# A change to a kernel

A Trainium2 kernel in Tile. Each change is traced through the code before it is run; then its result is given, and at the end why.

## The inputs

The reference program's inputs, by name, type and shape:

~~~text
x: float32 [2708, 256]
adj: float32 [2708, 2708]
L0_gnn_weight: float32 [512, 256]
L0_gnn_bias: float32 [256]
L1_gnn_W1: float32 [64, 256]
L1_gnn_W2: float32 [64, 64]
L1_gnn_W3: float32 [64, 256]
L1_gnn_U1: float32 [2, 256, 256]
L1_gnn_U2: float32 [2, 256, 256]
L1_gnn_ln_g: float32 [256]
L1_gnn_ln_b: float32 [256]
~~~

## The kernel

This version passes the check below. Parts that the changes do not touch are left out, as marked.

~~~python
import math
from contextlib import ExitStack
import concourse.bass as bass
import concourse.tile as tile
from concourse import mybir
from concourse.masks import make_identity
from concourse._compat import with_exitstack
FP = mybir.dt.float32
I32 = mybir.dt.int32
AF = mybir.ActivationFunctionType
ALU = mybir.AluOpType
AX = mybir.AxisListType
PSUM = bass.MemoryType.PSUM
DRAM = bass.MemoryType.DRAM
TOP_P = 0.9
LN_EPS = 1e-5
P = 128
CH = 512
SEG = 170
NS = 16
SEG2 = 136
NS2 = 20
TOP1 = 64
TOP2 = 48
WS = 5
GUESS = 2.76141059
STEPS = ((0.93339875, 14.44678062, 82.55022771), (0.98700001, 8.00991560, 128.06811957))
FEW = 20.0
TOP_S = 0.8999
TIE_EPS = 1.5e-5
KS = 7
CAP = 160
CPAD = 162
CW, CC = 126, 9
def chunks(N):
    return [(a, min(N, a + CH)) for a in range(0, N, CH)]
class Common:
    pass
@with_exitstack
def gnn_two_layer_kernel(ctx: ExitStack, tc: tile.TileContext, N, xT_d, x_d, adj_d, w0_d, b0_d,
                         w1_d, w2_d, w3_d, u1_d, u2_d, g_d, b_d, out_d):
    nc = tc.nc
    D = x_d.shape[1]
    DA = w1_d.shape[1]
    NB = (N + P - 1) // P
    DC = D // P
    assert N % 2 == 0 and NB % 2 == 0 and N * 2.0 ** -15 < 0.09 and DC == 2 and DA == 64
    assert SEG * (NS - 1) + 8 <= N <= SEG * NS == SEG2 * NS2 and N >= SEG2 * (NS2 - 1) + 8
    assert NB == 3 * KS + 1 and KS * CPAD == CW * CC and CAP % 8 == 0 and N < NB * P
    CHS = chunks(N)
    KH = NB // 2
    def rows(t):
        return min(P, N - t * P)
    const = ctx.enter_context(tc.tile_pool(name="const", bufs=1))
    dram = ctx.enter_context(tc.tile_pool(name="dram", bufs=1, space=DRAM))
    ctx.enter_context(tc.manual_schedule())
    c = Common()
    c.N, c.D, c.DA, c.NB, c.DC, c.KH, c.CHS, c.rows = N, D, DA, NB, DC, KH, CHS, rows
    c.adj_d, c.out_d = adj_d, out_d
    c.x1_d = dram.tile([N, D], FP, name="x1_d")
    c.x1b_d = dram.tile([N, D], FP, name="x1b_d")
    c.za_d = dram.tile([N, D], FP, name="za_d")
    c.list_d = dram.tile([NB, CW, CC], I32, name="list_d")
    c.adjc_d = dram.tile([NB, CW, CC * P], FP, name="adjc_d")
    c.yf_d = dram.tile([P, NB, D], FP, name="yf_d")
    c.v_d = dram.tile([P, NB, D], FP, name="v_d")
    c.spill = dram.tile([N, 2 * D], FP, name="spill")
    c.ident = const.tile([P, P], FP, name="ident")
    c.eps = const.tile([P, 1], FP, name="eps")
    c.w1 = const.tile([P, DC, DA], FP, name="w1")
    c.w3 = const.tile([P, DC, DA], FP, name="w3")
    c.w2 = const.tile([DA, DA], FP, name="w2")
    c.u1 = const.tile([P, DC, 2, D], FP, name="u1")
    c.u2 = const.tile([P, DC, 2, D], FP, name="u2")
    c.gb = const.tile([P, 2, D], FP, name="gb")
    c.rinv = const.tile([P, NB], FP, name="rinv")
    NF = 6 * NB + 2
    flags = const.tile([P, NF], FP, name="flags")
    fint = const.tile([1, 1], I32, name="fint")
    fast = ExitStack()
    with fast:
        fast_path(fast, tc, c, flags, fint, xT_d, x_d, w0_d, b0_d, w1_d, w2_d, w3_d, u1_d, u2_d, g_d, b_d)
    again = nc.values_load(fint[0:1, 0:1], min_val=0, max_val=P * NF,
                           skip_runtime_bounds_check_because="a count of 0/1 flags")
    with tc.If(again > 0):
        with ExitStack() as gen:
            general_path(gen, tc, c)
def ln_stats(nc, small, eps, h, p):
    st = small.tile([P, 6], FP, tag="bst", name="bst")
    nc.vector.bn_stats(st[:p], h[:p])
    mv = small.tile([P, 2], FP, tag="bmv", name="bmv", bufs=6)
    nc.vector.bn_aggr(mv[:p], st[:p])
    sd = small.tile([P, 1], FP, tag="bsd", name="bsd", bufs=6)
    nc.scalar.activation(sd[:p], mv[:p, 1:2], AF.Sqrt, bias=eps[:p], scale=1.0)
    return mv, sd
def ln_apply(nc, dst, h, p, mv, sd):
    nc.vector.reciprocal(sd[:p], sd[:p])
    nc.vector.tensor_scalar(dst, h[:p], mv[:p, 0:1], sd[:p], op0=ALU.subtract, op1=ALU.mult)
def fast_path(ctx, tc, c, flags, fint, xT_d, x_d, w0_d, b0_d, w1_d, w2_d, w3_d, u1_d, u2_d, g_d, b_d):
    nc = tc.nc
    N, D, DA, NB, DC, KH, CHS, rows = c.N, c.D, c.DA, c.NB, c.DC, c.KH, c.CHS, c.rows
    ident = c.ident
    adj_d, out_d, x1_d, za_d = c.adj_d, c.out_d, c.x1_d, c.za_d
    NW = SEG * NS
    NF = flags.shape[1]
    big = ctx.enter_context(tc.tile_pool(name="big", bufs=1))
    adjp = ctx.enter_context(tc.tile_pool(name="adjp", bufs=3))
    work = ctx.enter_context(tc.tile_pool(name="work", bufs=2))
    small = ctx.enter_context(tc.tile_pool(name="small", bufs=4))
    ps = ctx.enter_context(tc.tile_pool(name="ps", bufs=2, space=PSUM))
    def ps_lg():
        return ps.tile([P, 2, CH], FP, tag="lg", name="lg", bufs=1)
    def ps_tr():
        return ps.tile([P, 4, P], FP, tag="tr", name="tr")
    def ps_acc():
        return ps.tile([P, CH], FP, tag="acc", name="acc")
    def ps_misc():
        return ps.tile([P, CH], FP, tag="misc", name="misc")
    es = [big.tile([P, NW], FP, tag=f"E{i}", name=f"e{i}") for i in range(4)]
    for e in es:
        nc.gpsimd.memset(e[:, N:], 0.0)
    w0 = es[0][:, :2 * DC * D].rearrange("p (c e) -> p c e", e=D)
# ... lines 123 to 127 left out
    xT = big.tile([P, DC, N], FP, tag="Y", name="xT")
    xT_v = xT_d.rearrange("(c p) n -> p c n", p=P)
    for a, b in [(0, P), (P, CH)] + CHS[1:]:
        nc.sync.dma_start(out=xT[:, :, a:b], in_=xT_v[:, :, a:b])
    make_identity(nc, ident)
    nc.gpsimd.memset(c.eps, LN_EPS)
    nc.scalar.dma_start(out=b0, in_=b0_d[None, :].to_broadcast([P, D]))
# ... lines 135 to 143 left out
    fcol = small.tile([P, 1], FP, tag="fcol", name="fcol", bufs=1)
    onec = small.tile([P, 1], FP, tag="onec", name="onec", bufs=1)
    nc.gpsimd.memset(onec, 1.0)
    rinv = c.rinv
    x1 = big.tile([P, NB, D], FP, tag="x1", name="x1")
    adj_of = {}
    def adj_load(m, h):
        a = adjp.tile([P, KH, P], FP, tag="adj", name="adj_t")
        nc.sync.dma_start(out=a, in_=adj_d[m, :, h * KH:(h + 1) * KH, :])
        adj_of.setdefault(m, []).append(a)
    def adj_product(acc, m, y, n, stop):
        p = rows(m)
        halves = adj_of.pop(m)
        for k in range(NB):
            kw = rows(k)
            nc.tensor.matmul(acc[:p, :n], lhsT=halves[k // KH][:kw, k % KH, :p], rhs=y[:kw, k, :n],
                             start=k == 0, stop=stop and k == NB - 1)
    LAST = NB * P * NB - 1
    room = es[3]
    names = room[:, :NB * (NB - 1)].rearrange("p (m c) -> p m c", c=NB - 1)
    at = NB * (NB - 1)
    ramp = room[:, at:at + NB]
    some = room[:, at + NB:at + 2 * NB]
    first_room = room[:, at + 2 * NB:at + 2 * NB + 3 * P + 2 * CPAD]
    zero = room[:P - rows(NB - 1), 2 * P * 8:2 * P * 8 + D]
    nc.gpsimd.iota(ramp, pattern=[[-1, NB]], base=LAST, channel_multiplier=-NB,
                   allow_small_or_imprecise_dtypes=True)
    nc.gpsimd.memset(zero, 0.0)
    for y_d in (c.yf_d, c.v_d):
        nc.gpsimd.dma_start(out=y_d[rows(NB - 1):, NB - 1, :], in_=zero)
    ix = small.tile([P, NB, CC], I32, tag="ix", name="ix", bufs=1)
    def name_columns(m):
        for h in range(2):
            nc.vector.tensor_reduce(some[:, h * KH:(h + 1) * KH], adj_of[m][h], AX.X, ALU.max,
                                    apply_absolute_value=True)
        nc.vector.tensor_scalar(some, some, 0.0, None, op0=ALU.not_equal)
        for a, b, o in ((0, m, 0), (m + 1, NB, -1)):
            if a < b:
                nc.vector.scalar_tensor_tensor(names[:, m, a + o:b + o], ramp[:, a:b], -float(m * P * NB),
                                               some[:, a:b], op0=ALU.add, op1=ALU.mult)
    class Lists:
        def __init__(self, a, b, flag, room):
            self.a, self.b, self.n, self.flag = a, b, KS * (b - a), flag
            self.row = room[:, :3 * P]
            self.top = room[:, 3 * P:3 * P + CPAD]
            self.int = room[:, 3 * P + CPAD:3 * P + 2 * CPAD].bitcast(I32)
        def turn(self):
            n = self.n
            parts = names[:, self.a:self.b, :].rearrange("p m (s j) -> p (m s) j", j=3)
            tr = ps_tr()
            for j in range(3):
                nc.tensor.transpose(tr[:n, j, :], parts[:, :, j], ident)
            nc.scalar.copy(self.row[:n].rearrange("q (j p) -> q j p", j=3), tr[:n, :3, :])
            nc.vector.memset(self.top[:n, CAP:], 0.0)
        def take(self, i0, i1):
            n = self.n
            for i in range(i0, i1):
                t8 = self.top[:n, 8 * i:8 * i + 8]
                nc.vector.max(t8, self.row[:n])
                nc.vector.match_replace(self.row[:n], t8, self.row[:n], 0.0)
        def end(self):
            n, a, b = self.n, self.a, self.b
            nc.vector.tensor_reduce(self.row[:n, 1:2], self.row[:n], AX.X, ALU.max)
            nc.vector.tensor_scalar(self.flag[:n], self.row[:n, 1:2], 0.0, None, op0=ALU.is_gt)
            nc.vector.tensor_scalar(self.int[:n], self.top[:n], -1.0, float(LAST), op0=ALU.mult, op1=ALU.add)
            flat = c.list_d.rearrange("m p c -> (m p c)")[a * CW * CC:b * CW * CC]
            nc.gpsimd.dma_start(out=flat.rearrange("(r k) -> r k", k=CPAD), in_=self.int[:n])
            nc.gpsimd.dma_start(out=ix[:CW, a:b, :], in_=c.list_d[a:b].rearrange("m p c -> p m c"))
    adj_rows = adj_d.rearrange("m p k i -> (m p k) i")
    staged = {}
    def adj_gather(m):
        a = adjp.tile([P, KH, P], FP, tag="adj", name="adj_t")
        for i in range(CC):
            nc.gpsimd.indirect_dma_start(out=a[:CW, i, :], out_offset=None, in_=adj_rows,
                                         in_offset=bass.IndirectOffsetOnAxis(ap=ix[:CW, m, i:i + 1], axis=0))
        nc.gpsimd.tensor_scalar(ix[:CW, m, :], ix[:CW, m, :], m * P * NB, P * NB - 1, op0=ALU.subtract, op1=ALU.min)
        staged[m] = a
    def adj_store(m):
        nc.sync.dma_start(out=c.adjc_d[m], in_=staged.pop(m)[:CW, :CC, :].rearrange("p c i -> p (c i)"))
    adj_load(0, 0)
    adj_load(0, 1)
    y0 = big.tile([P, NB, D + 1], FP, tag="V", name="y0")
    nc.gpsimd.memset(y0[:, :, D:D + 1], 1.0)
    for t in range(NB):
        p = rows(t)
        py = ps_misc()
        for j in range(DC):
            nc.tensor.matmul(py[:p, :D], lhsT=xT[:, j, t * P:t * P + p], rhs=w0[:, DC + j, :],
                             start=j == 0, stop=j == DC - 1)
        if t % 2:
            nc.scalar.copy(y0[:p, t, :D], py[:p, :D])
        else:
            nc.vector.tensor_copy(y0[:p, t, :D], py[:p, :D])
    q = big.tile([P, N], FP, tag="Q", name="q")
    keys = [big.tile([P, (len(CHS) + 1) // 2, CH], FP, tag=f"K{s}", name=f"k{s}") for s in range(2)]
    wqq = small.tile([P, DC, 2, DA], FP, tag="wqq", name="wqq", bufs=1)
    for j in range(DC):
        tr = ps_tr()
        nc.tensor.transpose(tr[:DA, 0, :], c.w1[:, j, :], ident)
        nc.scalar.copy(w1n[:, j, :], tr[:DA, 0, :])
        pq = ps_misc()
        nc.tensor.matmul(pq[:, :DA], lhsT=w1n[:, j, :], rhs=c.w2, start=True, stop=True)
        for h in range(2):
            nc.scalar.copy(wqq[:, j, h, :], pq[:, :DA])
    def qk_project(s, a, b, src):
        n, i, h = b - a, a // CH // 2, a // CH % 2
        pq = ps_misc()
        for j in range(DC):
            nc.tensor.matmul(pq[:, :n], lhsT=wqq[:, j].rearrange("p h a -> p (h a)"), rhs=src(j),
                             start=j == 0, stop=j == DC - 1)
        o = slice(DA * h, DA * h + DA)
        pk = pq[:, CH - n:] if n <= CH // 2 else ps_misc()
        for j in range(DC):
            nc.tensor.matmul(pk[o, :n], lhsT=c.w3[:, j, :], rhs=src(j), start=j == 0, stop=j == DC - 1)
        nc.scalar.copy(q[:, a:b], pq[:, :n])
        nc.scalar.copy(keys[s][o, i, a % CH:a % CH + n], pk[o, :n])
    x1T = big.tile([P, DC, N], FP, tag="B", name="x1T")
    def x1_transpose(t):
        p = rows(t)
        tr = ps_tr()
        for j in range(DC):
            nc.tensor.transpose(tr[:, j, :p], x1[:p, t, j * P:(j + 1) * P], ident[:p, :p])
        nc.scalar.copy(x1T[:, :, t * P:t * P + p], tr[:, :DC, :p])
    def x1_qk(i):
        a, b = CHS[i]
        qk_project(0, a, b, lambda j: x1T[:, j, a:b])
    CB = CH // P
    ML = 16
    lists = Lists(0, ML, flags[:, NF - 2:NF - 1], first_room)
    for m in range(NB):
        p = rows(m)
        xt = work.tile([P, D], FP, tag="in", name="xt", bufs=3)
        nc.scalar.dma_start(out=xt[:p], in_=x_d[m * P:m * P + p, :])
        acc = ps_acc()
        name_columns(m)
        adj_product(acc, m, y0, D + 1, False)
        if m + 1 < NB:
            adj_load(m + 1, 0)
            adj_load(m + 1, 1)
        for j in range(DC):
            nc.tensor.matmul(acc[:p, :D], lhsT=xT[:, j, m * P:m * P + p], rhs=w0[:, j, :],
                             start=False, stop=j == DC - 1)
        if m:
            x1_transpose(m - 1)
        if m == ML:
            lists.turn()
        if m >= CB and m % CB == 0:
            x1_qk(m // CB - 1)
        h = work.tile([P, D], FP, tag="mid", name="h")
        nc.vector.tensor_add(h[:p], acc[:p, :D], b0[:p])
        nc.vector.scalar_tensor_tensor(h[:p], h[:p], 0.0, xt[:p], op0=ALU.max, op1=ALU.add)
        nc.vector.tensor_scalar(rinv[:p, m:m + 1], acc[:p, D:D + 1], 1.0, None, op0=ALU.add)
        mv, sd = ln_stats(nc, small, c.eps, h, p)
        nc.vector.reciprocal(rinv[:p, m:m + 1], rinv[:p, m:m + 1])
        ln_apply(nc, x1[:p, m, :], h, p, mv, sd)
        nc.sync.dma_start(out=x1_d[m * P:m * P + p, :], in_=x1[:p, m, :])
        xb = work.tile([P, D], FP, tag="x1b", name="xb")
        nc.vector.tensor_add(xb[:p], x1[:p, m, :], c.gb[:p, 1, :])
        nc.sync.dma_start(out=c.x1b_d[m * P:m * P + p, :], in_=xb[:p])
        if m >= ML:
            i = m - ML
            lists.take(CAP // 8 * i // (NB - ML), CAP // 8 * (i + 1) // (NB - ML))
    lists.end()
    lists = Lists(ML, NB, flags[:, NF - 1:], adjp.tile([P, KH, P], FP, tag="adj", name="adj_t").rearrange("p k i -> p (k i)"))
# ... lines 308 to 310 left out
    NL = (len(CHS) + 1) // 2
    def logits(s, t, i):
        p = rows(t)
        lg = ps_lg()
        cs = CHS[2 * i:2 * i + 2]
        for h, (a, b) in enumerate(cs):
            o = slice(DA * h, DA * h + DA)
            nc.tensor.matmul(lg[:p, h, :b - a], lhsT=q[o, t * P:t * P + p], rhs=keys[s][o, i, :b - a],
                             start=True, stop=True)
        a, b = cs[0][0], cs[-1][1]
        return lg.rearrange("p h n -> p (h n)")[:p, :b - a], a, b
    def logits1(t, i):
        lg, a, b = logits(0, t, i)
        nc.scalar.copy(es[t % 4][:rows(t), a:b], lg)
    NG = (NB + 3) // 4
    before = []
    def turn(t, g, y, acc, e):
# ... lines 328 to 330 left out
        for k in ks:
            kw = rows(k)
            nc.tensor.transpose(tr[:kw, k % 4, :p], e[:p, k * P:k * P + kw], ident[:p, :p])
        wT = work.tile([P, 4, P], FP, tag="wT", name="wT")
        full = sum(rows(k) == P for k in ks)
        nc.scalar.copy(wT[:, :full, :p], tr[:, :full, :p])
        if full < len(ks):
            kw = rows(ks[full])
            nc.scalar.copy(wT[:kw, full, :p], tr[:kw, full, :p])
        before.append((p, ks, wT, y, acc))
    def products(keep):
        if len(before) > keep:
            p, ks, wT, y, acc = before.pop(0)
            for k in ks:
                kw = rows(k)
                nc.tensor.matmul(acc[:p, :D], lhsT=wT[:kw, k % 4, :p], rhs=y[:kw, k, :],
                                 start=k == 0, stop=k == NB - 1)
    def seg_max(dst, src, p, step, width):
        for i in range(NS):
            w = min(width, N - SEG * i) if step == SEG else width
            nc.vector.max(dst[:p, i * 8:(i + 1) * 8], src[:p, i * step:i * step + w])
    def put_in_order(dst, n, cand, p):
        spare = small.tile([P, NS2 * 8], FP, tag="spare", name="spare", bufs=1)[:, :cand.shape[1]]
        src = cand
        for i in range(0, n, 8):
            nc.vector.max(dst[:p, i:i + 8], src[:p])
            if i + 8 < n:
                nc.vector.match_replace(spare[:p], dst[:p, i:i + 8], src[:p], -3.0e38)
                src = spare
    st1 = {}
    def extract1(t):
        p = rows(t)
        e = es[t % 4]
        cand = small.tile([P, NS2 * 8], FP, tag="cand", name="cand", bufs=2)[:, :NS * 8]
        seg_max(cand, e, p, SEG, SEG)
        cv = cand.rearrange("p (s k) -> p s k", k=8)
        nmax = small.tile([P, 1], FP, tag="nmax", name="nmax", bufs=3)
        nc.vector.tensor_reduce(nmax[:p], cv[:p, :, 0], AX.X, ALU.max, negate=True)
        srt = small.tile([P, TOP1 + 1], FP, tag="srt", name="srt", bufs=3)
        nc.vector.tensor_reduce(srt[:p, TOP1:], cv[:p, :, 7], AX.X, ALU.max)
        put_in_order(srt, TOP1, cand, p)
        st1[t] = (nmax, srt)
    def exps1(t):
        p = rows(t)
        e = es[t % 4]
        nmax, srt = st1[t]
        z = small.tile([P, 2], FP, tag="z1", name="z1", bufs=3)
        st1[t] = (srt, z)
        h = 11 * P
        def part(i):
            if i == 0:
                nc.scalar.activation(srt[:p], srt[:p], AF.Exp, bias=nmax[:p], scale=1.0)
            a, b = ((0, h), (h, N))[i]
            nc.scalar.activation(e[:p, a:b], e[:p, a:b], AF.Exp, bias=nmax[:p], scale=1.0,
                                 accum_out=z[:p, i:i + 1])
        return part
    def finish1(t):
        p = rows(t)
        e = es[t % 4]
        srt, z = st1.pop(t)
        s = srt[:p, :TOP1]
        sc = small.tile([P, 3 + 2 * WS], FP, tag="sc", name="sc", bufs=3)
        top, mass, tot, fm = (sc[:p, i:i + 1] for i in range(4))
        x = small.tile([P, TOP1 + 1], FP, tag="xs", name="xs", bufs=1)
        q = small.tile([P, TOP1], FP, tag="qs", name="qs", bufs=1)
# ... lines 396 to 399 left out
        th = small.tile([P, 1], FP, tag="th", name="th", bufs=3)
# ... lines 401 to 408 left out
        ra = small.tile([P, 1], FP, tag="ra", name="ra")
        nc.vector.reciprocal(ra[:p], tot)
        return ra
    yf = big.tile([P, NB, D], FP, tag="Y", name="yf")
    v = big.tile([P, NB, D], FP, tag="V", name="v")
    def u1_project(t):
        p = rows(t)
        pz = ps_acc()
        for j in range(DC):
            nc.tensor.matmul(pz[:p], lhsT=x1T[:, j, t * P:t * P + p],
                             rhs=c.u1[:, j].rearrange("p s e -> p (s e)"), start=j == 0, stop=j == DC - 1)
        nc.scalar.copy(v[:p, t, :], pz[:p, :D])
        nc.scalar.copy(yf[:p, t, :], pz[:p, D:])
        nc.sync.dma_start(out=c.yf_d[:p, t, :], in_=yf[:p, t, :])
    def u1_add(t):
        p = rows(t)
        nc.vector.scalar_tensor_tensor(v[:p, t, :], yf[:p, t, :], rinv[:p, t:t + 1], v[:p, t, :],
                                       op0=ALU.mult, op1=ALU.add)
    ya = big.tile([P, NB, D], FP, tag="B", name="ya")
    def step1_out(t, acc, ra):
        p = rows(t)
        xaT = work.tile([P, DC, P], FP, tag="xaT", name="xaT")
        xa = work.tile([P, D], FP, tag="in", name="xa", bufs=3)
        def scale():
            nc.scalar.activation(xa[:p], acc[:p, :D], AF.Copy, scale=ra[:p])
        def turn_out():
            tr = ps_tr()
            for j in range(DC):
                nc.tensor.transpose(tr[:, j, :p], xa[:p, j * P:(j + 1) * P], ident[:p, :p])
            nc.scalar.copy(xaT[:, :, :p], tr[:, :DC, :p])
        def project():
            qk_project(1, t * P, t * P + p, lambda j: xaT[:, j, :p])
            pz = ps_misc()
            for j in range(DC):
                nc.tensor.matmul(pz[:p], lhsT=xaT[:, j, :p], rhs=c.u2[:, j].rearrange("p s e -> p (s e)"),
                                 start=j == 0, stop=j == DC - 1)
            nc.scalar.copy(ya[:p, t, :], pz[:p, D:])
            za = work.tile([P, D], FP, tag="mid", name="za")
            nc.vector.tensor_add(za[:p], pz[:p, :D], x1[:p, t, :])
            nc.sync.dma_start(out=za_d[t * P:t * P + p, :], in_=za[:p])
        return scale, turn_out, project
    r_queue = [(s, m) for s in range(2) for m in range(NB)]
    r_now = []
    r_in, y_in = {}, {}
    arrived, loads, held = {}, {}, {}
    later = []
    ready = []
    def y_load(s, m):
        y = yg[:, m % 2]
        rows_d = (c.yf_d, c.v_d)[s].rearrange("p k d -> (p k) d")
        for i in range(CC):
            nc.gpsimd.indirect_dma_start(out=y[:CW, i, :], out_offset=None, in_=rows_d,
                                         in_offset=bass.IndirectOffsetOnAxis(ap=ix[:CW, m, i:i + 1], axis=0))
        y_in[s, m] = y
    def r_load(s, m):
        a = adjp.tile([P, KH, P], FP, tag="adj", name="adj_t")
        nc.sync.dma_start(out=a[:CW, :CC, :].rearrange("p c i -> p (c i)"), in_=c.adjc_d[m])
        nc.sync.dma_start(out=a[:rows(m), CC, :], in_=adj_d[m, :rows(m), m, :])
        if (s, m) not in y_in:
            y_load(s, m)
        y = y_in.pop((s, m))
        if s == 0:
            nc.sync.dma_start(out=y[:rows(m), CC, :], in_=c.yf_d[:rows(m), m, :])
        r_in[s, m] = a, y
    def r_units(n):
        for _ in range(n):
            s, m = r_queue[0]
            p = rows(m)
            if not r_now:
                r_now[:] = [ps_misc(), 0]
                if m + 1 < NB:
                    r_load(s, m + 1)
            acc, k = r_now
            a, y = r_in[s, m]
            kw = CW if k < CC else p
            rhs = v[:p, m, :] if s and k == CC else y[:kw, k, :]
            nc.tensor.matmul(acc[:p, :D], lhsT=a[:kw, k, :p], rhs=rhs, start=k == 0, stop=k == CC)
            r_now[1] += 1
            if k == CC:
                r_now.clear()
                r_queue.pop(0)
                r_in.pop((s, m))
                base = za_load(m) if s else None
                later.append(lambda s=s, m=m, acc=acc, base=base: r_out(s, m, acc, base))
    def za_load(m):
        if loads.get(m):
            loads[m] = 2
            return None
        loads[m] = 1
        base = work.tile([P, D], FP, tag="in", name="base", bufs=3)
        nc.sync.dma_start(out=base[:rows(m)], in_=za_d[m * P:m * P + rows(m), :])
        return base
    def r_out(s, m, acc, base):
        p = rows(m)
        if s == 0:
            nc.vector.scalar_tensor_tensor(v[:p, m, :], acc[:p, :D], rinv[:p, m:m + 1], v[:p, m, :],
                                           op0=ALU.mult, op1=ALU.add)
            nc.sync.dma_start(out=c.v_d[:p, m, :], in_=v[:p, m, :])
            if m == NB - 1:
                r_load(1, 0)
        else:
            tmp = work.tile([P, D], FP, tag="mid", name="rtmp")
            nc.vector.tensor_add(tmp[:p], acc[:p, :D], v[:p, m, :])
            arrive(m, base, tmp, rinv[:p, m:m + 1])
    def arrive(m, base, part, scale):
        p = rows(m)
        if base is None:
            h = base = held.pop(m)
        else:
            h = work.tile([P, D], FP, tag="h", name="h", bufs=5)
        nc.vector.scalar_tensor_tensor(h[:p], part[:p, :D], scale, base[:p], op0=ALU.mult, op1=ALU.add)
        if m in arrived:
            ready.append((m, h))
            return
        arrived[m] = True
        if loads.pop(m) == 2:
            held[m] = h
        else:
            nc.sync.dma_start(out=za_d[m * P:m * P + p, :], in_=h[:p])
    def e2(t):
        return es[(t + 2) % 4]
    HC = 2 * CH
    F = N / HC
    halfn = small.tile([P, 1], FP, tag="halfn", name="halfn", bufs=1)
    nc.gpsimd.memset(halfn, N / 2)
    ranks = small.tile([P, 8], FP, tag="ranks", name="ranks", bufs=1)
    nc.gpsimd.iota(ranks, pattern=[[1, 8]], base=0, channel_multiplier=0, allow_small_or_imprecise_dtypes=True)
    bulk = small.tile([P, 5, NB], FP, tag="bulk", name="bulk", bufs=1)
    nc.gpsimd.memset(bulk[:, :3, :], 1.0)
    nc.gpsimd.memset(bulk[:, 3:, :], 0.0)
    class Block:
        def __init__(self, t):
            self.t, self.p = t, rows(t)
            self.all = small.tile([P, 18], FP, tag="st2", name="st2", bufs=4)
            names = "z0 z1 z2 rz nz roots half relu sign n kept m d g l0 l1 u0 u1".split()
            for i, n in enumerate(names):
                setattr(self, n, self.all[:self.p, i:i + 1])
            self.l, self.u = (self.l0, self.l1), (self.u0, self.u1)
            self.z = bulk[:self.p, 0, t:t + 1]
            self.nmax = small.tile([P, 1], FP, tag="nmax", name="nmax", bufs=3)[:self.p]
    def shift(b, lg):
        nc.vector.tensor_reduce(b.nmax, lg[:, :P], AX.X, ALU.max, negate=True)
        nc.vector.tensor_scalar(b.half, b.nmax, 0.5, math.log(F * GUESS ** 0.5), op0=ALU.mult, op1=ALU.add)
    def exps2(b, i, lg, a, c_):
        nc.scalar.activation(e2(b.t)[:b.p, a:c_], lg, AF.Exp, bias=b.nmax, scale=1.0,
                             accum_out=b.all[:b.p, i:i + 1])
        if i == 0:
            nc.scalar.activation(e2(b.t)[:b.p, HC:2 * HC], lg, AF.Exp, bias=b.half, scale=0.5, accum_out=b.roots)
    def begin_search(b):
        nc.vector.tensor_reduce(b.z, b.all[:b.p, :NL], AX.X, ALU.add)
        nc.vector.reciprocal(b.rz, b.z)
        nc.vector.tensor_scalar(b.nz, b.z, -1.0, None, op0=ALU.mult)
        nc.vector.tensor_scalar(b.l0, b.roots, b.roots, b.rz, op0=ALU.mult, op1=ALU.mult)
    n_u = 0
    def begin1(t, n):
        nonlocal n_u
        for i in range(NL):
            logits1(t, i)
            for _ in range(n):
                u1_project(n_u)
                n_u += 1
# ... lines 570 to 578 left out
    part = exps1(1)
    part(0), part(1)
    for t in range(n_u, NB):
        u1_project(t)
    extract1(2)
    ends = None
    blocks = {}
    for t in range(NB):
        if t == NB - 3:
            yg = big.tile([P, 2, CC + 1, D], FP, tag="Y", name="yg")
        acc = ps_acc()
        part = exps1(t + 2) if t + 2 < NB else None
        b = None
        if t >= NB - 3:
            b = blocks[t - (NB - 3)] = Block(t - (NB - 3))
        ra_next = finish1(t + 1) if t + 1 < NB else None
        for g in range(NG):
            turn(t, g, x1, acc, es[t % 4])
            if ends and 1 <= g <= 3:
                ends[g - 1]()
            if g < NL and t + 3 < NB:
                logits1(t + 3, g)
            if b and g in (0, 2):
                lg = logits(1, b.t, g // 2)
                if g == 0:
                    shift(b, lg[0])
            if b and g in (1, 3):
                exps2(b, g // 2, *lg)
            if part and g in (3, 4):
                part(g - 3)
            products(1)
            if g == 4 and NB - 3 <= t < NB - 1:
                y_load(0, t - (NB - 3))
            if g == 0 and t > 1:
                adj_store(t - 2)
            if g == 2:
                for k in range(2 * t, min(NB, 2 * t + 2)):
                    u1_add(k)
                if t + 3 < NB:
                    extract1(t + 3)
                if t < 9:
                    lists.take(2 * t + 2, 2 * t + 4)
                if t == 8:
                    lists.end()
            if g == 3:
                adj_gather(t)
        ends = step1_out(t, acc, ra)
        ra = ra_next
    products(0)
    for m in sorted(staged):
        adj_store(m)
    r_load(0, 0)
    for f in ends:
        f()
    tile1 = big.tile([P, 2 * NW], FP, tag="x1", name="w")
    w = tile1[:, :NW]
    scr = tile1[:, NW:]
    def try_act(b, k, part):
        e = e2(b.t)[:b.p, :N]
        if part == 0:
            nc.scalar.activation(scr[:b.p, :N], e, AF.Relu, bias=b.nz, scale=b.l[k], accum_out=b.relu)
            return
        if part == 1:
            nc.scalar.activation(scr[:b.p, :N], e, AF.Sign, bias=b.nz, scale=b.l[k], accum_out=b.sign)
            return
        if part == 2:
            nc.scalar.activation(b.n, b.sign, AF.Identity, bias=halfn[:b.p], scale=0.5)
            return
        nc.scalar.activation(b.u[k], b.relu, AF.Identity, bias=b.n, scale=b.rz)
        if k == 0:
# ... lines 649 to 651 left out
    def level(b, l):
        nc.vector.reciprocal(b.d, l)
        nc.vector.tensor_scalar(b.d, b.d, b.z, None, op0=ALU.mult)
    def try_dve(b, k):
        e = e2(b.t)[:b.p, :N]
        level(b, b.l[k])
        nc.vector.scalar_tensor_tensor(w[:b.p, :N], e, b.d, e, op0=ALU.is_ge, op1=ALU.mult, accum_out=b.m)
        nc.vector.tensor_scalar(b.u[k], b.m, b.rz, b.l[k], op0=ALU.mult, op1=ALU.mult)
        if k == 0:
            keep, slope, down = STEPS[0]
            nc.vector.tensor_scalar(b.kept, b.l0, keep + TOP_P * slope, -down, op0=ALU.mult, op1=ALU.add)
            nc.vector.scalar_tensor_tensor(b.l1, b.u0, -slope, b.kept, op0=ALU.mult, op1=ALU.add)
    def last_level(b):
        keep, slope, down = STEPS[1]
        nc.vector.scalar_tensor_tensor(b.g, b.l1, TOP_P, b.u1, op0=ALU.mult, op1=ALU.subtract)
        nc.vector.tensor_scalar(b.kept, b.l1, keep, -down, op0=ALU.mult, op1=ALU.add)
        nc.vector.tensor_scalar(b.n, b.n, b.g, FEW, op0=ALU.add, op1=ALU.is_gt)
        nc.vector.scalar_tensor_tensor(b.kept, b.g, slope, b.kept, op0=ALU.mult, op1=ALU.add)
        nc.vector.scalar_tensor_tensor(b.g, b.l1, TOP_S, b.u1, op0=ALU.mult, op1=ALU.is_gt)
        nc.vector.tensor_scalar(b.kept, b.kept, b.n, 1.0e-20, op0=ALU.mult, op1=ALU.max)
        nc.vector.scalar_tensor_tensor(b.kept, b.g, b.l1, b.kept, op0=ALU.mult, op1=ALU.max)
        level(b, b.kept)
    ras = {}
    def finish2(b):
        t, p = b.t, b.p
        sc = small.tile([P, 3 + 2 * WS], FP, tag="sc", name="sc", bufs=3)
# ... lines 678 to 682 left out
        cand = small.tile([P, NS2 * 8], FP, tag="cand", name="cand", bufs=2)
# ... lines 684 to 688 left out
        srt = small.tile([P, TOP1 + 1], FP, tag="srt", name="srt", bufs=3)
# ... lines 690 to 692 left out
        x = small.tile([P, TOP1 + 1], FP, tag="xs", name="xs", bufs=1)
        q_ = small.tile([P, TOP1], FP, tag="qs", name="qs", bufs=1)[:p, :TOP2]
# ... lines 695 to 701 left out
        eq = small.tile([P, NS2 * 8], FP, tag="spare", name="eq", bufs=1)
        part = small.tile([P, WS, 8], FP, tag="part", name="part", bufs=1)
# ... lines 704 to 710 left out
        nc.vector.tensor_scalar(part[:p], part[:p], th, None, op0=ALU.mult)
        nc.vector.tensor_reduce(most, num, AX.X, ALU.max)
        W = NW // WS
        for i in range(WS):
# ... lines 715 to 719 left out
        ra = small.tile([P, 1], FP, tag="ra", name="ra")
# ... lines 721 to 723 left out
    class Final:
        def __init__(self, t, h):
            self.t, self.h, self.p = t, h, rows(t)
        def load(self):
            t, p = self.t, self.p
            self.x1 = work.tile([P, D], FP, tag="x1b", name="x1b", bufs=2)
            nc.sync.dma_start(out=self.x1[:p], in_=c.x1b_d[t * P:t * P + p, :])
        def stats(self):
            p = self.p
            st = small.tile([P, 6], FP, tag="bst", name="bst")
            nc.vector.bn_stats(st[:p], self.h[:p])
            self.mv = small.tile([P, 2], FP, tag="bmv", name="bmv", bufs=6)
            nc.vector.bn_aggr(self.mv[:p], st[:p])
        def root(self):
            p = self.p
            self.sd = small.tile([P, 1], FP, tag="bsd", name="bsd", bufs=6)
            nc.scalar.activation(self.sd[:p], self.mv[:p, 1:2], AF.Sqrt, bias=c.eps[:p], scale=1.0)
        def middle(self):
            h, p, x1b, sd, mv = self.h, self.p, self.x1, self.sd, self.mv
            nc.vector.reciprocal(sd[:p], sd[:p])
            nc.vector.scalar_tensor_tensor(h[:p], h[:p], mv[:p, 0:1], c.gb[:p, 0, :],
                                           op0=ALU.subtract, op1=ALU.mult)
            nc.vector.scalar_tensor_tensor(h[:p], h[:p], sd[:p], x1b[:p], op0=ALU.mult, op1=ALU.add)
            self.stats()
        def end(self):
            t, p = self.t, self.p
            o = work.tile([P, D], FP, tag="mid", name="o")
            ln_apply(nc, o[:p], self.h, p, self.mv, self.sd)
            nc.sync.dma_start(out=out_d[t * P:t * P + p, :], in_=o[:p])
    def final_slot(i):
        if i == 2:
            while ready and len(finals) < 2:
                finals.append(Final(*ready.pop(0)))
        stages = {2: ["load"], 3: ["stats"], 4: ["root", "middle"], 5: ["root"], 0: ["end"]}
        for n in stages.get(i, []):
            for f in finals:
                getattr(f, n)()
        if i == 0:
            finals.clear()
    accs = {}
    each = NB * (CC + 1)
    first = 2 * (CC + 1)
    units = {p: (each - first) * (p + 1) // 11 - (each - first) * p // 11 for p in range(11)}
    units.update({p: each * (p - 11) // 11 - each * (p - 12) // 11 for p in range(12, 23)})
    assert first + sum(units.values()) == 2 * each
    b0, b1, b2 = (blocks[t] for t in range(3))
    for b in (b0, b1, b2):
        exps2(b, 2, *logits(1, b.t, 2))
        r_units(3)
        if b is b2:
# ... lines 774 to 777 left out
    lg = logits(1, 3, 0)
    r_units(first - 9)
    try_act(b0, 1, 1)
    try_act(b0, 1, 2)
    for per in range(NB + 1):
        n_r = units.get(per, 0)
        b_act = blocks.get(per + 1)
        b_dve = blocks.get(per)
        t_mul = per - 1 if per else None
        if per:
            accs[t_mul] = ps_acc()
        masks = None
        b_exp = None
        if per and per + 2 < NB:
            b_exp = blocks[per + 2] = Block(per + 2)
        for g in range(NG):
            n = n_r * (g + 1) // NG - n_r * g // NG
            now, later[:] = later[:], []
            if g == 0:
                if b_exp:
                    shift(b_exp, lg[0])
                r_units(n)
            if per:
                turn(t_mul, g, ya, accs[t_mul], e2(t_mul))
            if b_exp and g in (1, 3):
                lg = logits(1, b_exp.t, (g + 1) // 2)
            if g == NG - 1 and 3 < per + 3 < NB:
                lg = logits(1, per + 3, 0)
            if g:
                r_units(n)
            products(1 if per else 0)
            if b_exp and g in (0, 1, 3):
                exps2(b_exp, (g + 1) // 2, *lg)
            if b_act:
                for k, part in {0: ((0, 0),), 1: ((0, 1), (0, 2), (0, 3)), 2: ((1, 0),), 3: ((1, 1), (1, 2), (1, 3))}.get(g, ()):
                    try_act(b_act, k, part)
            if g == 0:
                if b_dve:
                    last_level(b_dve)
                    masks = finish2(b_dve)
                    next(masks)
                final_slot(0)
                if per > 1:
                    t = t_mul - 1
                    base = za_load(t)
                    later.append(lambda t=t, base=base: arrive(t, base, accs.pop(t), ras.pop(t)[:rows(t)]))
            elif masks:
                if b_exp and g == 4:
                    begin_search(b_exp)
                next(masks, None)
            for f in now:
                f()
            if g:
                final_slot(g)
    nc.vector.tensor_scalar(flags[:, 2 * NB:3 * NB], bulk[:, 0, :], 1.0e30, None, op0=ALU.is_ge)
    nc.vector.tensor_scalar(flags[:, 3 * NB:4 * NB], bulk[:, 1, :], 0.0, None, op0=ALU.is_le)
    nc.vector.scalar_tensor_tensor(flags[:, 4 * NB:5 * NB], bulk[:, 2, :], 1.0 + TIE_EPS, bulk[:, 3, :],
                                   op0=ALU.mult, op1=ALU.is_lt)
    nc.vector.tensor_scalar(flags[:, 5 * NB:6 * NB], bulk[:, 4, :], 8.0, None, op0=ALU.is_ge)
    nc.vector.tensor_reduce(fcol, flags, AX.X, ALU.add)
    products(0)
    pf = ps_misc()
    nc.tensor.matmul(pf[:1, :1], lhsT=fcol, rhs=onec, start=True, stop=True)
    nc.vector.tensor_copy(fint, pf[:1, :1])
    t = NB - 1
    base = za_load(t)
    while later:
        later.pop(0)()
    final_slot(0)
    arrive(t, base, accs.pop(t), ras.pop(t)[:rows(t)])
    while ready or finals:
        for g in (2, 3, 4, 5, 0):
            final_slot(g)
    assert not r_queue and len(arrived) == NB
def general_path(ctx, tc, c):
    nc = tc.nc
    N, D, DA, NB, DC, KH, rows = c.N, c.D, c.DA, c.NB, c.DC, c.KH, c.rows
    NCH = len(c.CHS)
    H = N // 2
    ident, w1, w2, w3, u1, u2, gb, rinv = c.ident, c.w1, c.w2, c.w3, c.u1, c.u2, c.gb, c.rinv
    adj_d, out_d, spill = c.adj_d, c.out_d, c.spill
    big = ctx.enter_context(tc.tile_pool(name="gbig", bufs=1))
    ep = ctx.enter_context(tc.tile_pool(name="gep", bufs=4))
    adjp = ctx.enter_context(tc.tile_pool(name="gadjp", bufs=3))
    work = ctx.enter_context(tc.tile_pool(name="gwork", bufs=2))
    small = ctx.enter_context(tc.tile_pool(name="gsmall", bufs=4))
    ps = ctx.enter_context(tc.tile_pool(name="gps", bufs=2, space=PSUM))
    def ps_lg():
        return ps.tile([P, CH], FP, tag="lg", name="lg")
    def ps_tr():
        return ps.tile([P, 4, P], FP, tag="tr", name="tr")
    def ps_acc():
        return ps.tile([P, CH], FP, tag="acc", name="acc")
    def ps_misc():
        return ps.tile([P, CH], FP, tag="misc", name="misc")
    adj_of = {}
    def adj_load(m):
        halves = []
        for h in range(2):
            a = adjp.tile([P, KH, P], FP, tag="adj", name="adj_t")
            nc.sync.dma_start(out=a, in_=adj_d[m, :, h * KH:(h + 1) * KH, :])
            halves.append(a)
        adj_of[m] = halves
    def adj_product(acc, m, y, n, stop):
        p = rows(m)
        halves = adj_of.pop(m)
        for k in range(NB):
            kw = rows(k)
            nc.tensor.matmul(acc[:p, :n], lhsT=halves[k // KH][:kw, k % KH, :p], rhs=y[:kw, k, :n],
                             start=k == 0, stop=stop and k == NB - 1)
    x1 = big.tile([P, NB, D], FP, tag="x1", name="x1")
    x1T = big.tile([P, DC, N], FP, tag="B", name="x1T")
# ... lines 890 to 896 left out
    qk = big.tile([P, 2, N], FP, tag="A", name="qk")
    def qk_project(s, a, b, src):
# ... lines 899 to 907 left out
        aT = work.tile([DA, CH], FP, tag="wide", name="aT")
# ... lines 909 to 915 left out
    yf = big.tile([P, NB, D], FP, tag="Y", name="yf")
    v = big.tile([P, NB, D], FP, tag="V", name="v")
# ... lines 918 to 925 left out
    scr = big.tile([P, 2, N], FP, tag="B", name="scr")
    e_of, nmax_of, z_of = {}, {}, {}
    def logits(s, t):
        p = rows(t)
        o = slice(DA * s, DA * s + DA)
        e = ep.tile([P, N], FP, tag="E", name="e")
        e_of[t] = e
        for i in range(NCH):
            a, b = i * CH, min(N, (i + 1) * CH)
            lg = ps_lg()
            nc.tensor.matmul(lg[:p, :b - a], lhsT=qk[o, 0, t * P:t * P + p], rhs=qk[o, 1, a:b],
                             start=True, stop=True)
            nc.scalar.copy(e[:p, a:b], lg[:p, :b - a])
    def exps(t):
        p = rows(t)
        e = e_of[t]
        nmax = small.tile([P, 1], FP, tag="nmax", name="nmax")
        nc.vector.tensor_reduce(nmax[:p], e[:p], AX.X, ALU.max, negate=True)
        z = small.tile([P, 1], FP, tag="z", name="z")
        z_of[t] = z
        nc.scalar.activation(e[:p], e[:p], AF.Exp, bias=nmax[:p], scale=1.0, accum_out=z[:p])
    def probs(t):
        p = rows(t)
        z = z_of.pop(t)
        nc.vector.reciprocal(z[:p], z[:p])
        nc.scalar.activation(e_of[t][:p], e_of[t][:p], AF.Copy, scale=z[:p])
    def search(ts, hooks):
        G = len(ts)
        th = small.tile([P, G], FP, tag="th", name="th")
        mass = small.tile([P, G], FP, tag="mass", name="mass")
        cand = small.tile([P, G], FP, tag="cand", name="cand")
        base = small.tile([P, G], FP, tag="base", name="base")
# ... lines 958 to 976 left out
    def keep(t, th):
# ... lines 978 to 982 left out
        sums = small.tile([P, 4], FP, tag="sums", name="sums")
        nc.vector.scalar_tensor_tensor(gt, e[:p], th, e[:p], op0=ALU.is_gt, op1=ALU.mult,
                                       accum_out=sums[:p, 0:1])
        before = small.tile([P, 1], FP, tag="before", name="before")
# ... lines 987 to 996 left out
        ra = small.tile([P, 1], FP, tag="ra", name="ra")
# ... lines 998 to 1001 left out
    def attend(t, y):
        p = rows(t)
        e = e_of.pop(t)
        acc = ps_acc()
        def products(k0, wT):
            for k in range(k0, min(NB, k0 + 4)):
                kw = rows(k)
                nc.tensor.matmul(acc[:p, :D], lhsT=wT[:kw, k - k0, :p], rhs=y[:kw, k, :],
                                 start=k == 0, stop=k == NB - 1)
        last = None
        for k0 in range(0, NB, 4):
# ... lines 1013 to 1017 left out
            wT = work.tile([P, 4, P], FP, tag="wT", name="wT")
# ... lines 1019 to 1028 left out
    def step1_out(t, ra):
        p = rows(t)
        acc = attend(t, x1)
        xa = work.tile([P, D], FP, tag="in", name="xa")
        nc.scalar.activation(xa[:p], acc[:p, :D], AF.Copy, scale=ra[:p])
        tr = ps_tr()
        for j_ in range(DC):
            nc.tensor.transpose(tr[:, j_, :p], xa[:p, j_ * P:(j_ + 1) * P], ident[:p, :p])
        xaT = work.tile([P, DC, P], FP, tag="xaT", name="xaT")
        nc.scalar.copy(xaT[:, :, :p], tr[:, :DC, :p])
        qk_project(1, t * P, t * P + p, lambda j_: xaT[:, j_, :p])
        pz = ps_acc()
        for j_ in range(DC):
            nc.tensor.matmul(pz[:p], lhsT=xaT[:, j_, :p], rhs=u2[:, j_].rearrange("p s e -> p (s e)"),
                             start=j_ == 0, stop=j_ == DC - 1)
        za = work.tile([P, 2 * D], FP, tag="wide", name="za")
        nc.scalar.copy(za[:p], pz[:p])
        nc.sync.dma_start(out=spill[t * P:t * P + p, :], in_=za[:p])
    racc_of, r2_of = {}, {}
    def r_product(s, m):
        acc = ps_acc()
        racc_of[m] = acc
        adj_product(acc, m, (yf, v)[s], D, True)
        if not (s == 1 and m == NB - 1):
            adj_load((m + 1) % NB)
    def r_out(s, m):
        p = rows(m)
        acc = racc_of.pop(m)
        y = (yf, v)[s]
        tmp = work.tile([P, D], FP, tag="mid", name="rtmp")
# ... lines 1059 to 1063 left out
        za = work.tile([P, D], FP, tag="in", name="zain")
        nc.sync.dma_start(out=za[:p], in_=spill[m * P:m * P + p, :D])
        r2 = work.tile([P, D], FP, tag="r2", name="r2", bufs=4)
# ... lines 1067 to 1070 left out
    def final_stages(t, ra, acc):
# ... lines 1072 to 1074 left out
        def s0():
            nc.vector.scalar_tensor_tensor(h[:p], acc[:p, :D], ra[:p], h[:p], op0=ALU.mult, op1=ALU.add)
            st["ln"] = ln_stats(nc, small, c.eps, h, p)
        def s1():
            ln_apply(nc, h[:p], h, p, *st["ln"])
            nc.gpsimd.tensor_mul(h[:p], h[:p], gb[:p, 0, :])
            nc.gpsimd.tensor_add(h[:p], h[:p], gb[:p, 1, :])
            nc.gpsimd.tensor_add(h[:p], h[:p], x1[:p, t, :])
        def s2():
            st["ln"] = ln_stats(nc, small, c.eps, h, p)
        def s3():
            o = work.tile([P, D], FP, tag="mid", name="o")
            ln_apply(nc, o[:p], h, p, *st["ln"])
            nc.sync.dma_start(out=out_d[t * P:t * P + p, :], in_=o[:p])
        return [s0, s1, s2, s3]
    adj_load(0)
    for s in range(2):
        pairs = [(t, t + 1) for t in range(0, NB, 2)]
        if s == 1:
            ya = big.tile([P, NB, D], FP, tag="Y", name="ya")
# ... lines 1095 to 1125 left out
def kernel(x, adj, L0_gnn_weight, L0_gnn_bias, L1_gnn_W1, L1_gnn_W2, L1_gnn_W3, L1_gnn_U1, L1_gnn_U2,
# ... lines 1127 to 1152 left out
    for name, a in sent.items():
        a = np.ascontiguousarray(a)
        arrays[f"in_{name}"] = a
        args.append(nc.dram_tensor(f"in_{name}", a.shape, mybir.dt.from_np(a.dtype), kind="ExternalInput").ap())
    args.append(nc.dram_tensor("out_0", (n, d), FP, kind="ExternalOutput").ap())
# ... lines 1158 to 1162 left out
~~~

## The check

Each version is built for the chip and then run in the instruction-level simulator with its race detector on. The run must end, and the outputs must be finite and agree with the reference within bounds. A version can fail by a data race, a semaphore race, a deadlock, NaN or inf, wrong values, a read of memory that it has not written, or a refusal by the build. The simulator fills memory that was never written with NaN and refuses most reads of bytes that still belong to an earlier tile. Tile gives a tile its slot at its first write; tiles of one tag take their slots in the order in which the code first writes them, while other ready work may be reordered; a deadlock over slots is found when the kernel is built.

## Change 1, to the kernel above

~~~diff
--- before.py
+++ after.py
@@ -64,6 +64,7 @@
     c.adjc_d = dram.tile([NB, CW, CC * P], FP, name="adjc_d")
     c.yf_d = dram.tile([P, NB, D], FP, name="yf_d")
     c.v_d = dram.tile([P, NB, D], FP, name="v_d")
+    c.yc_d = dram.tile([2, CW, CC, D], FP, name="yc_d")
     c.spill = dram.tile([N, 2 * D], FP, name="spill")
     c.ident = const.tile([P, P], FP, name="ident")
     c.eps = const.tile([P, 1], FP, name="eps")
@@ -112,8 +113,11 @@
         return ps.tile([P, 2, CH], FP, tag="lg", name="lg", bufs=1)
     def ps_tr():
         return ps.tile([P, 4, P], FP, tag="tr", name="tr")
-    def ps_acc():
-        return ps.tile([P, CH], FP, tag="acc", name="acc")
+    def ps_acc(t=None):
+        acc = ps.tile([P, CH], FP, tag="acc", name="acc")
+        if t == NB - 1:
+            nc.vector.memset(acc[:, :D + 1], 0.0)
+        return acc
     def ps_misc():
         return ps.tile([P, CH], FP, tag="misc", name="misc")
     es = [big.tile([P, NW], FP, tag=f"E{i}", name=f"e{i}") for i in range(4)]
@@ -151,11 +155,28 @@
         a = adjp.tile([P, KH, P], FP, tag="adj", name="adj_t")
         nc.sync.dma_start(out=a, in_=adj_d[m, :, h * KH:(h + 1) * KH, :])
         adj_of.setdefault(m, []).append(a)
+    EDGE = NB - 1
+    EW = 32
+    assert rows(EDGE) <= EW and 4 * EW == P
+    fold = small.tile([P, EW], FP, tag="fold", name="fold", bufs=1)
+    nc.vector.tensor_reduce(fold, ident.rearrange("p (j i) -> p i j", i=EW), AX.X, ALU.add)
+    def edge_sum(acc, n, stop=True):
+        p = rows(EDGE)
+        four = work.tile([P, 4, P], FP, tag="wT", name="four").rearrange("p k i -> p (k i)")
+        nc.scalar.copy(four[:, :n], acc[:, :n])
+        whole = ps_acc()
+        nc.tensor.matmul(whole[:p, :n], lhsT=fold[:, :p], rhs=four[:, :n], start=True, stop=stop)
+        return whole
     def adj_product(acc, m, y, n, stop):
         p = rows(m)
         halves = adj_of.pop(m)
         for k in range(NB):
             kw = rows(k)
+            if m == EDGE:
+                o = EW * (k % 4)
+                nc.tensor.matmul(acc[o:o + p, :n], lhsT=halves[k // KH][:kw, k % KH, :p], rhs=y[:kw, k, :n],
+                                 start=k < 4, stop=k >= NB - 4)
+                continue
             nc.tensor.matmul(acc[:p, :n], lhsT=halves[k // KH][:kw, k % KH, :p], rhs=y[:kw, k, :n],
                              start=k == 0, stop=stop and k == NB - 1)
     LAST = NB * P * NB - 1
@@ -274,9 +295,11 @@
         p = rows(m)
         xt = work.tile([P, D], FP, tag="in", name="xt", bufs=3)
         nc.scalar.dma_start(out=xt[:p], in_=x_d[m * P:m * P + p, :])
-        acc = ps_acc()
+        acc = ps_acc(m)
         name_columns(m)
         adj_product(acc, m, y0, D + 1, False)
+        if m == EDGE:
+            acc = edge_sum(acc, D + 1, False)
         if m + 1 < NB:
             adj_load(m + 1, 0)
             adj_load(m + 1, 1)
@@ -343,6 +366,11 @@
             p, ks, wT, y, acc = before.pop(0)
             for k in ks:
                 kw = rows(k)
+                if p < P:
+                    o = EW * (k % 4)
+                    nc.tensor.matmul(acc[o:o + p, :D], lhsT=wT[:kw, k % 4, :p], rhs=y[:kw, k, :],
+                                     start=k < 4, stop=k >= NB - 4)
+                    continue
                 nc.tensor.matmul(acc[:p, :D], lhsT=wT[:kw, k % 4, :p], rhs=y[:kw, k, :],
                                  start=k == 0, stop=k == NB - 1)
     def seg_max(dst, src, p, step, width):
@@ -464,7 +492,10 @@
         a = adjp.tile([P, KH, P], FP, tag="adj", name="adj_t")
         nc.sync.dma_start(out=a[:CW, :CC, :].rearrange("p c i -> p (c i)"), in_=c.adjc_d[m])
         nc.sync.dma_start(out=a[:rows(m), CC, :], in_=adj_d[m, :rows(m), m, :])
-        if (s, m) not in y_in:
+        if s == 0 and 2 <= m < 4:
+            y_in[s, m] = yg[:, m % 2]
+            nc.sync.dma_start(out=y_in[s, m][:CW, :CC, :], in_=c.yc_d[m - 2])
+        elif (s, m) not in y_in:
             y_load(s, m)
         y = y_in.pop((s, m))
         if s == 0:
@@ -507,9 +538,8 @@
             if m == NB - 1:
                 r_load(1, 0)
         else:
-            tmp = work.tile([P, D], FP, tag="mid", name="rtmp")
-            nc.vector.tensor_add(tmp[:p], acc[:p, :D], v[:p, m, :])
-            arrive(m, base, tmp, rinv[:p, m:m + 1])
+            nc.vector.tensor_add(v[:p, m, :], acc[:p, :D], v[:p, m, :])
+            arrive(m, base, v[:, m, :], rinv[:p, m:m + 1])
     def arrive(m, base, part, scale):
         p = rows(m)
         if base is None:
@@ -582,11 +612,12 @@
         u1_project(t)
     extract1(2)
     ends = None
+    Y_AT = {NB - 9: 2, NB - 6: 3, NB - 3: 0, NB - 2: 1}
     blocks = {}
     for t in range(NB):
-        if t == NB - 3:
+        if t == NB - 10:
             yg = big.tile([P, 2, CC + 1, D], FP, tag="Y", name="yg")
-        acc = ps_acc()
+        acc = ps_acc(t)
         part = exps1(t + 2) if t + 2 < NB else None
         b = None
         if t >= NB - 3:
@@ -607,8 +638,11 @@
             if part and g in (3, 4):
                 part(g - 3)
             products(1)
-            if g == 4 and NB - 3 <= t < NB - 1:
-                y_load(0, t - (NB - 3))
+            if g == 4 and t in Y_AT:
+                y_load(0, Y_AT[t])
+            if g == 0 and t - 1 in Y_AT and Y_AT[t - 1] > 1:
+                m = Y_AT[t - 1]
+                nc.sync.dma_start(out=c.yc_d[m - 2], in_=y_in.pop((0, m))[:CW, :CC, :])
             if g == 0 and t > 1:
                 adj_store(t - 2)
             if g == 2:
@@ -622,9 +656,11 @@
                     lists.end()
             if g == 3:
                 adj_gather(t)
+        if t == EDGE:
+            products(0)
+            acc = edge_sum(acc, D)
         ends = step1_out(t, acc, ra)
         ra = ra_next
-    products(0)
     for m in sorted(staged):
         adj_store(m)
     r_load(0, 0)
@@ -762,9 +798,10 @@
             finals.clear()
     accs = {}
     each = NB * (CC + 1)
-    first = 2 * (CC + 1)
-    units = {p: (each - first) * (p + 1) // 11 - (each - first) * p // 11 for p in range(11)}
-    units.update({p: each * (p - 11) // 11 - each * (p - 12) // 11 for p in range(12, 23)})
+    first, second = 2 * (CC + 1), 3 * (CC + 1)
+    units = {p: (each - first - second) * p // 9 - (each - first - second) * (p - 1) // 9 for p in range(1, 10)}
+    units[0] = second
+    units.update({p: each * (p - 10) // 11 - each * (p - 11) // 11 for p in range(11, 22)})
     assert first + sum(units.values()) == 2 * each
     b0, b1, b2 = (blocks[t] for t in range(3))
     for b in (b0, b1, b2):
@@ -785,7 +822,7 @@
         b_dve = blocks.get(per)
         t_mul = per - 1 if per else None
         if per:
-            accs[t_mul] = ps_acc()
+            accs[t_mul] = ps_acc(t_mul)
         masks = None
         b_exp = None
         if per and per + 2 < NB:
@@ -822,9 +859,9 @@
                     base = za_load(t)
                     later.append(lambda t=t, base=base: arrive(t, base, accs.pop(t), ras.pop(t)[:rows(t)]))
             elif masks:
-                if b_exp and g == 4:
+                next(masks, None)
+                if b_exp and g == 5:
                     begin_search(b_exp)
-                next(masks, None)
             for f in now:
                 f()
             if g:
@@ -836,6 +873,7 @@
     nc.vector.tensor_scalar(flags[:, 5 * NB:6 * NB], bulk[:, 4, :], 8.0, None, op0=ALU.is_ge)
     nc.vector.tensor_reduce(fcol, flags, AX.X, ALU.add)
     products(0)
+    accs[EDGE] = edge_sum(accs[EDGE], D)
     pf = ps_misc()
     nc.tensor.matmul(pf[:1, :1], lhsT=fcol, rhs=onec, start=True, stop=True)
     nc.vector.tensor_copy(fint, pf[:1, :1])
~~~

### Trace

1. Hunks in order.
   - `c.yc_d`: new DRAM tile [2, CW, CC, D].
   - `ps_acc(t)`: memset of `acc[:, :D + 1]` when t is NB-1.
   - `fold`, `edge_sum`, and the `adj_product` edge branch: tag fold (1 buffer), a wT slot, a second acc bank.
   - Layer 0 loop: `ps_acc(m)` and `edge_sum(acc, D + 1, False)`.
   - `products`: branch for p < P.
   - `r_load`: m = 2, 3 read `c.yc_d`.
   - `r_out`, s = 1: sum in place in `v`, tag mid no longer used.
   - `Y_AT`: `yg` made at t = 12, early gathers and stores to `yc_d`.
   - `products(0)` moved into t == EDGE.
   - `units` respread; `begin_search` from g 4 to g 5; final `edge_sum`.

2. Sizes. NB = 22, D = 256, CC = 9, CW = 126, KH = 11, NG = 6, NL = 3. The asserts give N from 2690 to 2720, so rows(21) is at most 32. The example rows(21) = 20 is used below.

3. Edge matmuls in layer 0. k = 0..3 write partitions 0-19, 32-51, 64-83, 96-115 with start. k = 4 adds at 0, k = 11 at 96, and k = 18..21 at 64, 96, 0, 32 with stop. Does one start clear another's sum? The Trainium skill's PSUM page puts the zero region at bank × written quadrant, so each start touches only its own quadrant. 96 is a legal column tile start, and 20 rows stay inside the quadrant. k = 21 has K = 20 from row 0, also row tile start 0, in a quadrant other than its neighbour's.

4. What does `nc.scalar.copy(four[:, :n], acc[:, :n])` read at partitions 20-31? The VectorE memset wrote all 128 partitions over 257 fp32 columns. Matmuls leave inactive partitions' data alone, so these hold 0, not NaN. VectorE may write 4-byte PSUM. The memset is the tile's first write and Tile orders it before the matmuls.

5. `fold[p, i]` sums `ident[p, 32j + i]` over j, giving 1 where p % 32 == i. `make_identity(nc, ident)` stands before it. `fold[:, :20].T @ four` adds the four quadrants. With n = 257 the output is 1028 bytes, within a bank. In layer 0, `start=True, stop=False` is followed by the two w0 products with start False, so they add on `whole`. Column 256 keeps the row sum for `rinv`.

6. acc slots (2), layer 0: m = 21 takes m = 19's bank; `whole` takes m = 20's, whose readers `tensor_add` and the rinv line stand in iteration 20. Step 1: t = 21's memset takes t = 19's bank, read by `scale` at t = 20, g = 1. t = 20's bank is read by `scale` at t = 21, g = 1, before `whole`. Search phase: per = 22 takes accs[19], read at per 21, g 1; the last `whole` takes accs[20], read at per 22, g 1. No slot waits on code after its writer.

7. Is any product left when edge_sum reads? In step 1 each `products(1)` leaves one group; the moved `products(0)` pops it, with its stored acc, before `edge_sum`. At the end `products(0)` also precedes it. wT has 2 buffers; `four` takes g = 4's, whose matmuls have already been coded.

8. `yg` shares tag Y with `yf`. First write: t = 13, g 4. `u1_add` handles k = 2t, 2t+1, so the last `yf` read is t = 10, and the yf_d stores come before the loop. The slot frees in time. `ix[:, 2]` is converted by adj_gather(2) at t = 2 and `ix[:, 3]` at t = 3, before their gathers at 13 and 16. `yf_d` was filled by all u1_project calls and the zero rows.

9. yg halves: m = 2 goes in half 0 at t = 13, stored to yc_d[0] at t = 14; m = 3 in half 1 at 16, stored at 17; m = 0 at 19, m = 1 at 20. Tile holds the later gathers for the stores and the stores for all nine gathers. The shapes [126, 9, 256] agree. r_load(0, 2) comes at the start of unit m = 1, into half 0 after m = 0's matmuls; it also loads row CC from yf_d. r_load(0, 4) falls back to `y_load`. Every byte read was written.

10. Units: each = 220, first = 20, second = 30; periods 1-9 total 170, period 10 has none, periods 11-21 have 20 each. 20 + 30 + 170 + 220 = 440, as asserted. The last s = 0 block ends at per 9, g 5; r_out runs at per 10, g 0 and calls r_load(1, 0). s = 1 starts at per 11, so `r_in[1, 0]` exists, and v_d is fully stored by then.

11. misc slots: 20 units before the loop leave m = 0 and m = 1 unread, unless an unseen line drains them (lines 774-777 and part of `r_units`' surroundings are left out). At per 0, g 0, PE's m = 2 would then wait for VectorE's two r_out calls. Is there a cycle? VectorE's earlier work there, last_level and finish2's printed part, needs ScalarE results from es, not m = 2's product; the r_out inputs are complete. The wait ends. Later n is 5 per g, blocks finish 10 units apart, and r_out runs in the next g.

12. Arrivals: m = 0 finishes r at per 11, g 2; m = 17 at per 19, g 5, after its attention arrival at g 1. m = 18: attention arrives at per 20, g 1, then r loads at g 2. m = 19: r loads at per 20, g 5; per 21, g 0 sets loads to 2; r_out holds h; g 1 takes it. m = 20: r_out at per 21, g 3, attention at per 22. m = 21: r_out at per 22, g 0 stores za_d; the final `za_load` reloads it, ordered after that store. At most two finals, one or two ready and one passing h stay live, within 5. "in" holds at most two bases within 3.

13. In-place `v[:p, m, :]`: s = 1's k == CC matmul for m has been coded before r_out, other blocks gather from `v_d`, and v_d's store precedes. Exact overlap of output and input is one-for-one. `arrive` slices `part[:p, :D]` legally.

14. begin_search at g 5: exps2 parts come at g 0, 1, 3; its results are first read by try_act at the next period, g 0. `masks` stays truthy, so it runs for per 1-19.

15. SBUF, printed tiles in bytes: const 12664, big 156840, adjp 16896, work 18432, small 6352 + fold 128. It fits by a little under 400. Tiles in left-out lines are not counted, but fold alone adds 128.

16. Weighing: no fault followed to an end. The riskiest new access is the 128-partition read in `edge_sum`, closed by `nc.vector.memset(acc[:, :D + 1], 0.0)`; next is early `yg`, closed by u1_add's end at t = 10. Small doubts remain over space and unseen lines. The forecast is a pass.

Verdict before the run: it passes the check (chance of passing: 87 in 100).

### Result

The version passed the check. It also gave the right result on a Trainium2 chip.

## Why change 1 passed

A near version failed with a data race:

~~~text
PsumBankConflict: PSUM bank conflict (core 0): PE WRITE(acc_1555) and the earlier PE WRITE(acc_1555) both use PSUM bank 4, partitions 0-31, and nothing orders them: the earlier instruction is PE instruction #638 and engine PE is only synchronized with PE instructions through #637. PSUM collision: two Tensor Engine matmuls from different row tiles (stationary operands at SBUF partitions 0 and 32, tiling mode 32x32) write the same PSUM bank quadrant (partitions 0-19 and 0-19) without ordering. The PE array runs different row tiles of one tiling mode concurrently; on trn2 this is NRT error 1004 (PSUM_COLLISION) at 4 or more fp32 columns per matmul and silently wrong sums at 1-2 columns.
[cut]
~~~

From that version to this one:

~~~diff
--- before.py
+++ after.py
@@ -84,5 +84,5 @@
     again = nc.values_load(fint[0:1, 0:1], min_val=0, max_val=P * NF,
                            skip_runtime_bounds_check_because="a count of 0/1 flags")
-    with tc.If(again > 100000):
+    with tc.If(again > 0):
         with ExitStack() as gen:
             general_path(gen, tc, c)
@@ -158,5 +158,7 @@
     EDGE = NB - 1
     EW = 32
-    assert rows(EDGE) <= EW
+    assert rows(EDGE) <= EW and 4 * EW == P
+    fold = small.tile([P, EW], FP, tag="fold", name="fold", bufs=1)
+    nc.vector.tensor_reduce(fold, ident.rearrange("p (j i) -> p i j", i=EW), AX.X, ALU.add)
     def edge_sum(acc, n, stop=True):
         p = rows(EDGE)
@@ -164,7 +166,5 @@
         nc.scalar.copy(four[:, :n], acc[:, :n])
         whole = ps_acc()
-        for j in range(4):
-            o = slice(EW * j, EW * j + p)
-            nc.tensor.matmul(whole[:p, :n], lhsT=ident[o, o], rhs=four[o, :n], start=j == 0, stop=stop and j == 3)
+        nc.tensor.matmul(whole[:p, :n], lhsT=fold[:, :p], rhs=four[:, :n], start=True, stop=stop)
         return whole
     def adj_product(acc, m, y, n, stop):
~~~

The change was most exposed in `edge_sum`, where four quadrants of partial sums become one. The passing version uses a single matmul, `lhsT=fold[:, :p], rhs=four[:, :n]`: all 128 SBUF partitions contract at once, from row 0, so only one row tile writes `whole`. `fold` holds 1 where p % 32 == i, and the memset of `acc[:, :D + 1]` keeps unwritten partitions at 0.

The near version looped `lhsT=ident[o, o], rhs=four[o, :n]` over o starting at 0, 32, 64 and 96, all into `whole[:p, :n]`. The message names stationary operands at partitions 0 and 32, mode 32x32, both writing partitions 0-19 of bank 4. That fits j = 0 and j = 1, with rows(EDGE) = 20.

The rule is in both the message and the Trainium skill's PSUM page: TensorE writes from different row tiles of one tiling mode may not overlap in one bank and quadrant, and queue order does not separate them. The four-way products in `adj_product` and `products` split by output quadrant (column tiles) and all start at row 0, so they keep clear of it. The simulator passed the version, and the chip run separately gave the right result.

The trace in hindsight. The forecast was right. Step 3 tested row starts for the edge products, and steps 4, 5 and 7 closed the memset, the fold arithmetic and the order. Step 5 never asked what row tiles feed `whole`, the danger the near version met.

False: step 11, "wait for VectorE's two r_out calls": with two misc slots, m = 2 needs only m = 0's `r_out`. Step 11, "Later n is 5 per g": 5 is period 0 (30 / 6); the later periods that have units carry 18 to 20, so 3 or 4 per g.

Step 11 leaned on left-out lines. The pass settles its doubts over space and the misc wait. The space sum recounts to 211312.

To carry over. When partial sums in several partition quadrants are folded into one PSUM region, check the SBUF start partition of each matmul's operands: different row tiles of one tiling mode must not write one bank and quadrant unordered, and one 128-row contraction avoids it.
